# A change to a kernel

A Trainium2 kernel in raw Bass. Each change is traced through the code before it is run; then its result is given, and at the end why.

## The inputs

From the reference program:

~~~python
kernel_name = 'mk_seq_postln_d2_jaxref_r4_2edb25'
~~~

The reference program's inputs, by name, type and shape:

~~~text
L0_attn_x: float32 [2, 2048, 256]
L0_attn_qkv_w: float32 [768, 256]
L0_attn_qkv_b: float32 [768]
L0_attn_proj_w: float32 [256, 256]
L0_attn_proj_b: float32 [256]
L0_ffn_Wq: float32 [256, 256]
L0_ffn_routers: float32 [255, 256]
L0_ffn_leaf_keys: float32 [256, 256]
L0_ffn_leaf_values: float32 [256, 256]
L0_ffn_Wout_w: float32 [256, 256]
L0_ffn_Wout_b: float32 [256]
L1_attn_w_attn: float32 [256, 768]
L1_attn_w_proj: float32 [256, 256]
L1_attn_embk: float32 [256, 16]
L1_attn_embv: float32 [256, 16]
L1_ffn_Win: float32 [256, 64]
L1_ffn_bin_: float32 [64]
L1_ffn_W1: float32 [64, 16]
L1_ffn_b1: float32 [64, 16]
L1_ffn_W2: float32 [64, 16]
L1_ffn_b2: float32 [64]
L1_ffn_Wout: float32 [64, 256]
L1_ffn_bout: float32 [256]
~~~

## The kernel

This version passes the check below. Parts that the changes do not touch are left out, as marked.

~~~python
from contextlib import ExitStack
import concourse.bass as bass
from concourse import mybir
ALU = mybir.AluOpType
ACT = mybir.ActivationFunctionType
AX_X = mybir.AxisListType.X
F32 = mybir.dt.float32
BF16 = mybir.dt.bfloat16
I32 = mybir.dt.int32
P = 128
B, N, C = 2, 2048, 256
H, D = 16, 16
TOKENS = B * N
TILES = TOKENS // P
BT = N // P
QUAD = 4
NQUAD = H // QUAD
PASSES = B * NQUAD
DP = 32
BLK = 512
UNITS = N // BLK
SPLIT_Q = (0, 0, 1, 1, 0, 2)
SPLIT_K = (0, 1, 0, 1, 2, 0)
SROWS = len(SPLIT_Q) * D
# ... lines 25 to 28 left out
class Chain:
    def __init__(self, eng, sem):
        self.eng, self.sem, self.base, self.n = eng, sem, 1, 0
        eng.sem_inc(sem, 1)
    def turn(self, it, per):
        self.base, self.n = self.start + it * per, 0
    def enter(self):
        self.start = self.base + self.n
    def leave(self, turns, per):
        assert self.n == per, (self.n, per)
        self.base, self.n = self.start + turns * per, 0
    def did(self, ins):
        ins.then_inc(self.sem, 1)
        self.n += 1
    def settle(self, passed=None):
        if passed is not None:
            wait_apart(self.eng, self.sem, self.base + self.n, passed)
        else:
            self.eng.wait_ge(self.sem, self.base + self.n)
    def step(self, ins):
        self.did(ins)
        self.settle()
# ... lines 51 to 53 left out
def qkv_stage(nc, sem, pre, rope, ident, X, src, QKS, VS, kept=None):
# ... lines 55 to 69 left out
    with ExitStack() as c:
        sb = lambda name, shape, dt=F32: c.enter_context(nc.sbuf_tensor(pre + name, shape, dt))
        ps = lambda name, shape: c.enter_context(nc.psum_tensor(pre + name, shape, F32))
# ... lines 73 to 76 left out
        PARTS = [sb(f"PARTS{i}", [P, 3, 4, 4 * P], BF16) for i in range(2)]
        MINUS = sb("MINUS", [P, P], BF16)
        v_rows = lambda n: VST[n // 2 % 2][:, :, n % 2, :].rearrange("p q (h e) -> p q h e", h=QUAD)
        if rope:
            BIAS = sb("BIAS", [P, 3 * C])
# ... lines 82 to 86 left out
            table = lambda i, n: TAB[i][:, n, :].rearrange("p (a f) -> p a f", a=2).unsqueeze(2).broadcast_to([P, 2, H, D])
        else:
            EK, EV = sb("EK", [P, D]), sb("EV", [P, D])
# ... lines 90 to 93 left out
        part = lambda n, s: PARTS[n // 4 % 2][:, s, :, n % 4 * P:(n % 4 + 1) * P]
# ... lines 95 to 97 left out
        def _(sp):
            if rope:
                x_v = src["x"].rearrange("b (n p) c -> p (b n) c", p=P)
                load_x = lambda g: sp.dma_start(X[:, X_CUTS[g]:X_CUTS[g + 1], :], x_v[:, X_CUTS[g]:X_CUTS[g + 1], :]).then_inc(x_loaded[g], 16)
                sp.dma_start(ident[:, :], src["ident"]).then_inc(ident_loaded, 16)
                load_x(0)
            sp.dma_start(W[:, :, :], src["w"].rearrange("(k p) n -> p k n", p=P)).then_inc(w_loaded, 16)
            if rope:
                sp.dma_start(BIAS[:, :], src["bias"].partition_broadcast(P)).then_inc(tables_loaded, 16)
# ... lines 107 to 110 left out
            else:
                sp.dma_start(EK[:, :], src["ek"][MAXPOS - 1].partition_broadcast(P)).then_inc(tables_loaded, 16)
                sp.dma_start(EV[:, :], src["ev"][MAXPOS - 1].partition_broadcast(P)).then_inc(tables_loaded, 16)
                for g in range(4):
                    sp.dma_start(kept[:, 8 * g:8 * g + 8, :], X[:, 8 * g:8 * g + 8, :]).then_inc(x_kept, 16)
            for n in range(T + 4):
                if n < T and n % 2:
                    b, j = n // BT, n % BT - 1
# ... lines 119 to 121 left out
                if m >= 0 and m % 4 == 3:
                    b, t0, u = m // BT, (m % BT - 3) * P, m // 4 % 2
                    sp.wait_ge(lo_ready, m + 1)
                    for ch in range(4):
                        dst = QKS[b, ch // 2, :, (ch % 2) * P:(ch % 2 + 1) * P, t0:t0 + 4 * P]
                        sp.dma_start(dst.rearrange("s f t -> f s t"), PARTS[u][:, :, ch, :]).then_inc(qk_stored[u], 16)
# ... lines 128 to 137 left out
        def _(pe):
            def xt(n):
# ... lines 140 to 146 left out
                for k in range(2):
                    ins = nc.tensor.transpose(pXT[:, k * P:(k + 1) * P], X[:, n, k * P:(k + 1) * P], ident[:, :])
# ... lines 149 to 164 left out
            def turn(n):
# ... lines 166 to 168 left out
                for ch in range(4):
                    ins = nc.tensor.matmul(pT[n % 3][:, ch * P:(ch + 1) * P], QKR[n % 2][:, ch * P:(ch + 1) * P], ident[:, :], start=(ch == 0), stop=(ch == 3), skip_group_check=True)
                ins.then_inc(turned, 1)
            def take_hi_off(n):
# ... lines 173 to 175 left out
                nc.tensor.matmul(turned_of(n), MINUS[:, :], part(n, 0), start=False, stop=True, skip_group_check=True).then_inc(hi_off, 1)
# ... lines 177 to 187 left out
        def _(act):
            def copy_xt(n):
# ... lines 190 to 192 left out
                nc.scalar.activation(xT[n % 2][:, :, :], pXT[:, 0:C].rearrange("p (k t) -> p k t", k=2), ACT.Copy).then_inc(xt_copied, 1)
            def first_part(n):
# ... lines 195 to 197 left out
                nc.scalar.activation(part(n, 0), turned_of(n), ACT.Copy).then_inc(hi_ready, 1)
            def second_part(n):
                act.wait_ge(hi_off, n + 1)
                nc.scalar.activation(part(n, 1), turned_of(n), ACT.Copy).then_inc(mid_ready, 1)
            if rope:
                act.wait_ge(ident_loaded, 16)
            nc.scalar.activation(MINUS[:, :], ident[:, :], ACT.Copy, scale=-1.0).then_inc(minus_made, 1)
            copy_xt(0)
            for n in range(T + 3):
                if n + 1 < T:
                    copy_xt(n + 1)
                if 2 <= n < T + 2:
                    first_part(n - 2)
                if n >= 3:
                    second_part(n - 3)
        @block.vector
        def _(dve):
            dve.wait_ge(vst_set, 2)
            for i in range(2):
                nc.vector.memset(VST[i][:, :, :, :].rearrange("p q j (h e) -> p (q j h) e", h=QUAD)[:, :, D:D + 1], 1.0).then_inc(vst_set, 1)
            dve.wait_ge(tables_loaded, 16 * N_TABLES)
            dve.wait_ge(vst_set, 4)
            def rotate(n):
                dve.wait_ge(qkv_ready, n + 1)
                if n >= 4 and n % 2 == 0:
                    dve.wait_ge(v_stored[n // 2 % 2], 16 * (n // 4))
                pv = pV[n % 2][:, 0:C].rearrange("p (q h d) -> p q h d", q=NQUAD, h=QUAD)
                vst = v_rows(n)[:, :, :, 0:D]
                if rope:
                    nc.vector.tensor_tensor(QKB[n % 2][:, :], pQK[n % 2][:, :], BIAS[:, 0:512], ALU.add).then_inc(qk_taken, 1)
                    nc.vector.tensor_tensor(vst, pv, BIAS[:, 512:768].rearrange("p (q h d) -> p q h d", q=NQUAD, h=QUAD), ALU.add).then_inc(v_taken, 1)
                    dve.wait_ge(qk_taken, n + 1)
                    if n:
                        dve.wait_ge(rot_ready, 2 * n)
                    nc.vector.tensor_tensor(halves(T12), halves(QKB[n % 2]), table(0, n), ALU.mult).then_inc(products, 1)
                    nc.vector.tensor_tensor(halves(T34), halves(QKB[n % 2]), table(1, n), ALU.mult).then_inc(products, 1)
                    if n >= 2:
                        dve.wait_ge(turned, n - 1)
                    dve.wait_ge(products, 2 * n + 1)
                    nc.vector.tensor_tensor(pairs(QKR[n % 2])[:, :, 0], pairs(T12)[:, :, 0], pairs(T12)[:, :, 1], ALU.subtract).then_inc(rot_ready, 1)
                    dve.wait_ge(products, 2 * n + 2)
                    nc.vector.tensor_tensor(pairs(QKR[n % 2])[:, :, 1], pairs(T34)[:, :, 0], pairs(T34)[:, :, 1], ALU.add).then_inc(rot_ready, 1)
                else:
                    if n >= 2:
                        dve.wait_ge(turned, n - 1)
                    nc.vector.tensor_copy(QKR[n % 2][:, 0:C], pQK[n % 2][:, 0:C]).then_inc(rot_ready, 1)
                    heads = lambda t: t[:, :].unsqueeze(1).broadcast_to([P, H, D])
                    nc.vector.scalar_tensor_tensor(out=QKR[n % 2][:, C:2 * C].rearrange("p (h d) -> p h d", h=H), in0=pQK[n % 2][:, C:2 * C].rearrange("p (h d) -> p h d", h=H),
                                                   scalar=float(D) ** -0.5, in1=heads(EK), op0=ALU.mult, op1=ALU.add).then_inc(rot_ready, 1)
                    nc.vector.tensor_tensor(vst, pv, EV[:, :].unsqueeze(1).unsqueeze(1).broadcast_to([P, NQUAD, QUAD, D]), ALU.add).then_inc(v_taken, 1)
            def third_part(n):
                dve.wait_ge(mid_ready, n + 1)
                nc.vector.tensor_tensor(part(n, 2), turned_of(n), part(n, 1), ALU.subtract).then_inc(lo_ready, 1)
            for n in range(T + 3):
                if n < T:
                    rotate(n)
                if n >= 3:
                    third_part(n - 3)
HALF = 64
LEAD_STEPS = 5
def stack_slice(g, high):
    if g < 4:
        base, step = (HALF, 4) if high else (0, 4)
        return slice(base + g, base + HALF, step)
    base = 32 if high else HALF
# ... lines 263 to 271 stand in the diff
    v_loaded = [sem(pre + f"v_loaded{i}") for i in range(2)]
    PARTS = len(SPLIT_Q)
    S_TILES, ST_BANKS, PTS = 2, 3, 4
    units = [(quad, b, I) for quad in range(NQUAD) for b in range(B) for I in range(UNITS)]
    NU, NS = len(units), len(units) * BT
    def unit_scores(u):
# ... lines 278 to 297 stand in the diff
        KS = [sb(f"KS{i}", [P, QUAD, N], BF16) for i in range(2)]
        QS = [sb(f"QS{i}", [P, QUAD, BLK], BF16) for i in range(4)]
# ... lines 300 to 308 stand in the diff
        block = c.enter_context(nc.Block())
        def key_loads(eng, pair):
            quad, b = pair // B, pair % B
            for high in range(2):
                for g in range(PARTS):
                    feats = slice((quad * QUAD + 2 * high) * D, (quad * QUAD + 2 * high + 2) * D)
                    eng.dma_start(KS[pair % 2][stack_slice(g, high), 2 * high:2 * high + 2, :],
                                  QKS[b, 1, SPLIT_K[g], feats, :].rearrange("(h d) t -> d h t", d=D)).then_inc(k_loaded[pair % 2], 16)
        @block.sync
        def _(sp):
# ... lines 319 to 325 stand in the diff
                        part = QKS[b, 0, SPLIT_Q[g], feats, I * BLK:(I + 1) * BLK]
                        sp.dma_start(QS[u % 4][stack_slice(g, high), 2 * high:2 * high + 2, :],
# ... lines 328 to 334 stand in the diff
                if pair >= 2:
# ... lines 336 to 346 stand in the diff
            sp.wait_ge(set_up, 8)
            store_rows(0)
            for u in range(NU):
                if u + 3 < NU:
                    load_queries(u + 3)
                if u % UNITS == 0 and u // UNITS + 1 < NU // UNITS:
                    load_keys(u // UNITS + 1)
                    load_values(u // UNITS + 1)
                if u == 0:
                    for t, d in fetch:
                        sp.dma_start(t, d).then_inc(fetched, 16)
                if u + 1 < NU:
                    store_rows(u + 1)
        @block.gpsimd
        def _(pool):
            for i in range(2):
                pool.memset(KS[i][0:32, 2:4, :], 1.0).then_inc(set_up, 1)
                pool.memset(KS[i][SROWS:SROWS + 2, 0:2, :], 1.0).then_inc(set_up, 1)
            for i in range(4):
# ... lines 366 to 414 stand in the diff
                        pe.wait_ge(o_copied, u)
                for h in range(QUAD):
# ... lines 417 to 487 stand in the diff
RS_SLOTS, PS_SLOTS = 4, 6
def stack_rows(g):
    return slice(g, SROWS, len(SPLIT_K))
def unit_list():
    return [(quad, b, I) for quad in range(NQUAD) for b in range(B) for I in range(UNITS)]
def key_steps(u, I):
    band_only = list(range(4 * I + 1, 4 * I + 4))
    mixed = [j for j in range(4 * I - 2, 4 * I + 1) if j >= 0]
    far_only = list(range(0, 4 * I - 2))
    out = []
    for j in band_only + mixed + far_only:
        lo = max(0, j - 4 * I)
        out.append((u, "key", j, lo, min(4, max(lo, j + 3 - 4 * I))))
    return out + [(u, "rel", k, 0, 4) for k in range(2)]
def relative_attention_stage(nc, sem, pre, ident, AO, QKS, VS, RS, PS, src, finished):
    item_ready, item_taken = sem(pre + "item_ready"), sem(pre + "item_taken")
    st_ready, exp_done, pv_done = sem(pre + "st_ready"), sem(pre + "exp_done"), sem(pre + "pv_done")
    max_ready, pb_done, m_loaded = sem(pre + "max_ready"), sem(pre + "pb_done"), sem(pre + "m_loaded")
    o_copied, o_inverse, dve_chain = sem(pre + "o_copied"), sem(pre + "o_inverse"), sem(pre + "dve_chain")
    set_up, setup_loaded, set_pe = sem(pre + "set_up"), sem(pre + "setup_loaded"), sem(pre + "set_pe")
    pads, stacked = sem(pre + "pads"), sem(pre + "stacked")
    r_stored = [sem(pre + f"r_stored{i}") for i in range(4)]
    r_loaded = [sem(pre + f"r_loaded{i}") for i in range(8)]
    p_stored = [sem(pre + f"p_stored{i}") for i in range(4)]
    p_loaded = [sem(pre + f"p_loaded{i}") for i in range(4)]
    q_loaded = [sem(pre + f"q_loaded{i}") for i in range(4)]
    k_loaded = [sem(pre + f"k_loaded{i}") for i in range(2)]
    v_loaded = [sem(pre + f"v_loaded{i}") for i in range(2)]
    BANKS, PTS, RBS = 3, 3, 4
    units = unit_list()
    NU = len(units)
    steps = [s for u in range(NU) for s in key_steps(u, units[u][2])]
    first_step = [min(i for i, s in enumerate(steps) if s[0] == u) for u in range(NU)]
    last_step = [max(i for i, s in enumerate(steps) if s[0] == u) for u in range(NU)]
    last_band = [max(i for i, s in enumerate(steps) if s[0] == u and s[1] == "key" and s[4] > s[3]) for u in range(NU)]
    last_far = [max(i for i, s in enumerate(steps) if s[0] == u and s[1] == "key" and s[4] < 4) for u in range(NU)]
    exps_at, total = [], 0
    for s in steps:
        each = (s[4] > s[3]) + (s[4] < 4)
        exps_at.append((total + each, total + 2 * each))
        total += 2 * each
    tile_in = lambda u, t: 4 * units[u][2] + t
    band_tiles = lambda u, t: min(tile_in(u, t) + 1, 3)
    far_chunks = lambda u, t: max(0, (tile_in(u, t) - 2 + 3) // 4)
    band_cols = lambda u, t: slice(BAND - P * band_tiles(u, t), BAND)
    def period_items(p):
        scores = [[("s", p + 1, t, (h, ch)) for h in range(QUAD) for ch in range(far_chunks(p + 1, t))]
                  + [("b", p + 1, t, h) for h in range(QUAD)] for t in range(4)] if -1 <= p < NU - 1 else [[]] * 4
        rels = [[("r", p + 2, t, hp) for hp in range(2)] for t in range(4)] if -2 <= p < NU - 2 else [[]] * 4
        m = [("m", p + 1, 0, 0)] if -1 <= p < NU - 1 else []
        return scores[0] + scores[1] + rels[0] + scores[2] + rels[1] + scores[3] + m + rels[2] + rels[3]
    lead = period_items(-2) + period_items(-1)
    at_step = [[[], [], []] for _ in steps]
    probs_after = [[] for _ in steps]
    for u in range(NU):
        items, n = period_items(u), 3 * (last_step[u] - first_step[u] + 1)
        for k, item in enumerate(items):
            slot = k * n // len(items)
            at_step[first_step[u] + slot // 3][slot % 3].append(item)
            if item[0] == "b" and item[3] == QUAD - 1:
                probs_after[min(first_step[u] + slot // 3 + 1, last_step[u])].append((item[1], item[2]))
        if u:
            at_step[first_step[u] + 2][0].insert(0, ("o", u - 1, 0, 0))
    tail = [("o", NU - 1, 0, 0)]
    order = lead + [item for at in at_step for part in at for item in part] + tail
    number = {item: i for i, item in enumerate(order)}
    ps_slot, slot_before, taken = {}, {}, {}
    for g in range(4 * NU):
# ... lines 556 to 559 left out
    with ExitStack() as c:
        sb = lambda name, shape, dt=F32: c.enter_context(nc.sbuf_tensor(pre + name, shape, dt))
        ps = lambda name, shape: c.enter_context(nc.psum_tensor(pre + name, shape, F32))
        KS = [sb(f"KS{i}", [SROWS + 2, QUAD, N], BF16) for i in range(2)]
        QS = [sb(f"QS{i}", [SROWS + 2, QUAD, BLK], BF16) for i in range(4)]
        V = [sb(f"V{i}", [P, BT, QUAD * DP]) for i in range(2)]
        PT = [sb(f"PT{i}", [P, QUAD, BLK]) for i in range(PTS)]
        RB = [sb(f"RB{i}", [P, QUAD, MAXPOS]) for i in range(RBS)]
        BD = [sb(f"BD{i}", [P, QUAD, BAND]) for i in range(8)]
        REL = [sb(f"REL{i}", [P, QUAD, MAXPOS]) for i in range(4)]
        OT = [sb(f"OT{i}", [P, BLK]) for i in range(2)]
        MX = [sb(f"MX{i}", [P, QUAD, 5]) for i in range(2)]
        NEG, NHI, NLO = sb("NEG", [P, QUAD]), sb("NHI", [P, QUAD], BF16), sb("NLO", [P, QUAD], BF16)
        MR = [sb(f"MR{i}", [P, QUAD, 4]) for i in range(2)]
        MT, REC = sb("MT", [16, 2, P], BF16), sb("REC", [P, 4, QUAD])
        EK, EV, EKL, EVL = sb("EK", [P, 2, D]), sb("EV", [P, 2, D]), sb("EKL", [P, D]), sb("EVL", [P, D])
        EVR = sb("EVR", [P, 2, DP])
        ES = sb("ES", [SROWS, MAXPOS], BF16)
        ET = [PT[0][0:D, i, 0:P].bitcast(BF16) for i in range(3)]
        EREST = PT[1][0:D, 0, 0:MAXPOS]
        PAD = BD[7]
        pS = [ps(f"pS{i}", [P, 512]) for i in range(BANKS)]
        pST = [ps(f"pST{i}", [P, 2, 512]) for i in range(2)]
# ... lines 583 to 585 left out
        def _(sp):
            def load_queries(u):
                quad, b, I = units[u]
                if u >= 4:
                    sp.wait_ge(st_ready, 2 * (last_far[u - 4] + 1))
                for g in range(len(SPLIT_Q)):
                    part = QKS[b, 0, SPLIT_Q[g], quad * QUAD * D:(quad + 1) * QUAD * D, I * BLK:(I + 1) * BLK]
                    sp.dma_start(QS[u % 4][stack_rows(g), :, :], part.rearrange("(h d) t -> d h t", d=D)).then_inc(q_loaded[u % 4], 16)
            def load_keys(pair):
                quad, b = pair // B, pair % B
                if pair >= 2:
                    sp.wait_ge(st_ready, 2 * (last_far[4 * pair - 5] + 1))
                for g in range(len(SPLIT_K)):
                    part = QKS[b, 1, SPLIT_K[g], quad * QUAD * D:(quad + 1) * QUAD * D, :]
                    sp.dma_start(KS[pair % 2][stack_rows(g), :, :], part.rearrange("(h d) t -> d h t", d=D)).then_inc(k_loaded[pair % 2], 16)
            def load_values(pair):
                quad, b = pair // B, pair % B
                if pair >= 2:
                    sp.wait_ge(pv_done, last_step[4 * pair - 5] + 1)
                sp.dma_start(V[pair % 2][:, :, :], VS[b, quad, :, :, :]).then_inc(v_loaded[pair % 2], 16)
            def store_bias(u, t):
                g = 4 * u + t
                sp.wait_ge(item_taken, number[("r", u, t, 1)] + 1)
# ... lines 609 to 611 left out
            def load_bias(u, t):
                g = 4 * u + t
                sp.wait_ge(r_stored[g % 4], 16 * (g // 4 + 1))
                if u >= 2:
                    sp.wait_ge(st_ready, 2 * (last_band[u - 2] + 1))
# ... lines 617 to 626 left out
            def load_rel(u, t):
                g = 4 * u + t
                sp.wait_ge(p_stored[g % 4], 16 * (g // 4 + 1))
                if u:
                    sp.wait_ge(st_ready, 2 * (last_step[u - 1] + 1))
# ... lines 632 to 634 left out
            def store_rows(u):
                sp.wait_ge(item_taken, number[("m", u, 0, 0)] + 1)
                for part in range(2):
                    sp.dma_start(QS[u % 4][SROWS + part:SROWS + part + 1, :, :], MT[:, part, :]).then_inc(m_loaded, 16)
# ... lines 639 to 645 left out
            sp.wait_ge(set_up, 2)
# ... lines 647 to 652 left out
            sp.wait_ge(set_up, 10)
# ... lines 654 to 657 left out
            for p in range(-2, NU):
# ... lines 659 to 661 left out
                if -1 <= p < NU - 3:
                    load_queries(p + 3)
                if p >= 0 and p % 4 == 1 and p // 4 + 1 < NU // 4:
# ... lines 665 to 689 left out
        def _(pool):
            for n, (t, value) in enumerate(((PAD[:, :, 0:P], BIG), (PAD[:, :, P:2 * P], 0.0), (KS[0][SROWS:SROWS + 2, :, :], 1.0),
                                            (KS[1][SROWS:SROWS + 2, :, :], 1.0), (EVR[:, :, :], 0.0))):
                if n:
                    pool.wait_ge(set_up, n)
                pool.memset(t, value).then_inc(set_up, 1)
# ... lines 696 to 698 left out
        def _(pe):
            pe.wait_ge(set_up, 6)
# ... lines 701 to 704 left out
            def do_item(item):
                kind, u, t, k = item
                n, pair = number[item], u // 4
                bank = pS[n % BANKS]
                if n >= BANKS:
                    pe.wait_ge(item_taken, n - BANKS + 1)
                q_of = lambda h: QS[u % 4][0:SROWS, h, t * P:(t + 1) * P]
                if kind == "r":
                    if t == 0 and k == 0:
                        pe.wait_ge(q_loaded[u % 4], 16 * len(SPLIT_Q) * (u // 4 + 1))
                    for e in range(2):
                        ins = nc.tensor.matmul(bank[:, e * MAXPOS:(e + 1) * MAXPOS], q_of(2 * k + e), ES[:, :], start=True, stop=True)
                elif kind == "s":
                    h, ch = k
                    if u % 4 == 0:
                        pe.wait_ge(k_loaded[pair % 2], 16 * len(SPLIT_K) * (pair // 2 + 1))
                    lo, hi = ch * 512, min(ch * 512 + 512, (tile_in(u, t) - 2) * P)
                    ins = nc.tensor.matmul(bank[:, 0:hi - lo], q_of(h), KS[pair % 2][0:SROWS, h, lo:hi], start=True, stop=True)
                elif kind == "b":
                    if u % 4 == 0:
                        pe.wait_ge(k_loaded[pair % 2], 16 * len(SPLIT_K) * (pair // 2 + 1))
                    nb = band_tiles(u, t)
                    lo = (tile_in(u, t) + 1 - nb) * P
                    ins = nc.tensor.matmul(bank[:, 0:nb * P], q_of(k), KS[pair % 2][0:SROWS, k, lo:lo + nb * P], start=True, stop=True)
                elif kind == "m":
                    pe.wait_ge(max_ready, 4 * u + 4)
                    ins = nc.tensor.transpose(bank[0:16, 0:P], MR[u % 2][:, :, :].rearrange("p h t -> p (h t)"), ident[:, :])
                else:
                    pe.wait_ge(o_copied, u + 1)
                    for tt in range(4):
                        ins = nc.tensor.transpose(bank[:, tt * P:(tt + 1) * P], OT[u % 2][:, tt * P:(tt + 1) * P], ident[:, :])
                ins.then_inc(item_ready, 1)
            def scores(s, hh):
                u, kind, j, lo, f0 = steps[s]
                pair = u // 4
                if s:
                    pe.wait_ge(exp_done, exps_at[s - 1][hh])
                if hh == 0 and kind == "key" and f0 < 4:
                    pe.wait_ge(m_loaded, 32 * (u + 1))
                for h in (2 * hh, 2 * hh + 1):
# ... lines 745 to 747 left out
                    for t in range(lo, f0):
                        g = 4 * u + t
                        if kind == "rel":
                            if hh == 0 and h == 0 and j == 0:
                                pe.wait_ge(p_loaded[g % 4], 16 * (g // 4 + 1))
                            part = REL[g % 4][:, h, j * P:(j + 1) * P]
                        else:
# ... lines 755 to 757 left out
                            part = BD[g % 8][:, h, c0:c0 + P]
                        ins = nc.tensor.transpose(out[:, t * P:(t + 1) * P], part, ident[:, :])
                ins.then_inc(st_ready, 1)
            def values(s):
                u, kind, j, lo, f0 = steps[s]
# ... lines 763 to 787 left out
        def _(act):
# ... lines 789 to 793 left out
            def probs(u, t):
                g = 4 * u + t
                act.wait_ge(max_ready, g + 1)
                for h in range(QUAD):
                    part = BD[g % 8][:, h, band_cols(u, t)]
# ... lines 799 to 818 left out
        def _(dve):
# ... lines 820 to 831 left out
            def do_item(item):
                kind, u, t, k = item
                n, g = number[item], 4 * u + t
                bank = pS[n % BANKS]
                dve.wait_ge(item_ready, n + 1)
                if kind == "r":
                    if g >= RBS and k == 0:
                        dve.wait_ge(r_stored[g % 4], 16 * (g // 4))
                    nc.vector.tensor_copy(RB[g % RBS][:, 2 * k:2 * k + 2, :], bank[:, :].rearrange("p (h j) -> p h j", h=2)).then_inc(item_taken, 1)
                elif kind == "s":
                    h, cc = k
                    width = min(512, (tile_in(u, t) - 2) * P - cc * 512)
                    nc.vector.tensor_reduce(MX[g % 2][:, h, 3 - cc:4 - cc], bank[:, 0:width], AX_X, ALU.max).then_inc(item_taken, 1)
                elif kind == "b":
                    cols, far = band_cols(u, t), far_chunks(u, t)
                    if k == 0:
                        dve.wait_ge(r_loaded[g % 8], 16 * (g // 8 + 1))
                    part = BD[g % 8][:, k, cols]
                    nc.vector.tensor_tensor_reduce(part, bank[:, 0:P * band_tiles(u, t)], part, 1.0, -3.0e38,
                                                   ALU.add, ALU.max, MX[g % 2][:, k, 4:5]).then_inc(item_taken, 1)
                    if k == QUAD - 1:
                        dve.wait_ge(item_taken, n + 1)
                        ch.step(nc.vector.tensor_reduce(NEG[:, :], MX[g % 2][:, :, 4 - far:5], AX_X, ALU.max, negate=True))
                        ch.step(nc.vector.tensor_copy(NHI[:, :], NEG[:, :]))
                        ch.step(nc.vector.tensor_tensor(NLO[:, :], NEG[:, :], NHI[:, :], ALU.subtract))
                        nc.vector.tensor_tensor(MR[u % 2][:, :, t], NHI[:, :], NLO[:, :], ALU.add).then_inc(max_ready, 1)
                elif kind == "m":
                    if u:
                        dve.wait_ge(m_loaded, 32 * u)
                    ch.step(nc.vector.tensor_copy(MT[:, 0, :], bank[0:16, 0:P]))
                    nc.vector.tensor_tensor(MT[:, 1, :], bank[0:16, 0:P], MT[:, 0, :], ALU.subtract).then_inc(item_taken, 1)
                else:
                    quad, b, I = units[u]
                    o = bank[:, :].rearrange("p (t h e) -> p t h e", t=4, h=QUAD)
                    dve.wait_ge(item_taken, n)
                    nc.vector.reciprocal(REC[:, :, :].unsqueeze(3), o[:, :, :, D:D + 1]).then_inc(o_inverse, 1)
                    dve.wait_ge(o_inverse, u + 1)
                    tile0 = b * BT + 4 * I
                    dst = AO[:, tile0:tile0 + 4, quad * QUAD * D:(quad + 1) * QUAD * D].rearrange("p t (h d) -> p t h d", h=QUAD)
                    nc.vector.tensor_tensor(dst, o[:, :, :, 0:D], REC[:, :, :].unsqueeze(3).broadcast_to([P, 4, QUAD, D]), ALU.mult).then_inc(item_taken, 1)
# ... lines 872 to 898 left out
def project_stage(nc, sem, pre, ident, X, AO, w_dram, bias_dram, kept=None):
    xs_ready, xt_ready, xt_copied = sem(pre + "xs_ready"), sem(pre + "xt_ready"), sem(pre + "xt_copied")
    y_ready, y_taken, bias_added = sem(pre + "y_ready"), sem(pre + "y_taken"), sem(pre + "bias_added")
    passed = sem("passed")
    inverse_done, half_done = sem(pre + "inverse_done"), sem(pre + "half_done")
    loaded, stats_done, root_done, dve_chain = sem(pre + "loaded"), sem(pre + "stats_done"), sem(pre + "root_done"), sem(pre + "dve_chain")
# ... lines 905 to 909 left out
    with ExitStack() as c:
        sb = lambda name, shape, dt=F32: c.enter_context(nc.sbuf_tensor(pre + name, shape, dt))
        ps = lambda name, shape: c.enter_context(nc.psum_tensor(pre + name, shape, F32))
        W = sb("W", [P, 2, C])
        BIAS = sb("BIAS", [P, C]) if bias_dram is not None else None
# ... lines 915 to 1010 left out
def middle_stage(nc, sem, pre, ident, X, AO, wt, fetched, QKS, VS, kept):
# ... lines 1012 to 1025 left out
    PROJ, OUT, LOGITS, LEAF_T, X2_T, QKV, TURN, HALVES = 1, 7, 3, 6, 8, 9, 10, 11
# ... lines 1027 to 1030 left out
    with ExitStack() as c:
        sb = lambda name, shape, dt=F32: c.enter_context(nc.sbuf_tensor(pre + name, shape, dt))
        ps = lambda name, shape: c.enter_context(nc.psum_tensor(pre + name, shape, F32))
# ... lines 1034 to 1045 left out
        PARTS = [sb(f"PARTS{i}", [P, 3, 4, 4 * P], BF16) for i in range(2)]
# ... lines 1047 to 1049 left out
        part = lambda n, s: PARTS[n // 4 % 2][:, s, :, n % 4 * P:(n % 4 + 1) * P]
# ... lines 1051 to 1053 left out
        def _(sp):
            for p in range(PERIODS + 1):
# ... lines 1056 to 1065 left out
                if n >= 0 and n % 4 == 3:
                    b, t0, u = n // BT, (n % BT - 3) * P, n // 4 % 2
                    sp.wait_ge(lo_ready, n + 1)
                    for ch in range(4):
                        dst = QKS[b, ch // 2, :, (ch % 2) * P:(ch % 2 + 1) * P, t0:t0 + 4 * P]
# ... lines 1071 to 1241 left out
        def _(dve):
# ... lines 1243 to 1267 left out
            def add(s, n):
# ... lines 1269 to 1330 left out
def mlp_stage(nc, sem, pre, ident, X, src, out):
    xs_ready, bias_added, xt_ready, xt_copied = sem(pre + "xs_ready"), sem(pre + "bias_added"), sem(pre + "xt_ready"), sem(pre + "xt_copied")
# ... lines 1333 to 1338 left out
    loaded, stats_done, root_done, dve_chain = sem(pre + "loaded"), sem(pre + "stats_done"), sem(pre + "root_done"), sem(pre + "dve_chain")
# ... lines 1340 to 1352 left out
    with ExitStack() as c:
        sb = lambda name, shape, dt=F32: c.enter_context(nc.sbuf_tensor(pre + name, shape, dt))
        ps = lambda name, shape: c.enter_context(nc.psum_tensor(pre + name, shape, F32))
# ... lines 1356 to 1372 left out
        pS, pG = ps("pS", [P, 512]), ps("pG", [P, 512])
# ... lines 1374 to 1401 left out
        def _(pe):
# ... lines 1403 to 1430 left out
            def reduce(g, ck):
# ... lines 1432 to 1435 left out
                rows = slice(32 * (ck % 4), 32 * (ck % 4) + 32)
                nc.tensor.matmul(pG[rows, :], W2[:, ck, :], HID[ck][:, :], start=(ck < 4), stop=(ck >= 4),
                                 tile_position=(0, 32 * (ck % 4)), skip_group_check=True).then_inc(chunk_added, 1)
# ... lines 1439 to 1546 left out
def build(nc, a, out):
    with ExitStack() as ctx:
        semaphores = {}
        cleared = []
        def sem(name):
            if name not in semaphores:
                semaphores[name] = cleared.pop() if cleared else ctx.enter_context(nc.semaphore(name))
            return semaphores[name]
        sb = lambda name, shape, dt=F32: ctx.enter_context(nc.sbuf_tensor(name, shape, dt))
        dram = lambda name, shape, dt=F32: nc.dram_tensor(name, shape, dt, kind="Internal").ap()
        ident = sb("ident", [P, P])
        AO = sb("AO", [P, TILES, C])
# ... lines 1559 to 1563 left out
        with nc.sbuf_tensor("X", [P, TILES, C], F32) as X:
            qkv_stage(nc, sem, "a_", True, ident, X,
                      dict(w=a["L0_qkv_wT"], bias=a["L0_attn_qkv_b"], tables=(a["rope_even"], a["rope_odd"]),
                           ident=a["identity"], x=a["L0_attn_x"]), QKS0, VS0)
# ... lines 1568 to 1570 left out
            with ExitStack() as weights:
                wt, fetch = {}, []
                for name, shape, d in (("BC", [P, C], spread(a["L0_attn_proj_b"])), ("WP", [P, 2, C], halves(a["L0_proj_wT"])),
# ... lines 1574 to 1577 left out
                    wt[name] = weights.enter_context(nc.sbuf_tensor("w_" + name, shape, F32))
                    fetch.append((wt[name][tuple(slice(None) for _ in shape)], d))
                fetched = sem("fetched")
# ... lines 1581 to 1588 left out
        with nc.sbuf_tensor("Y", [P, TILES, C], F32) as Y:
# ... lines 1590 to 1602 left out
    row = 32 * (m // 8 % 4) + 8 * (m // 32) + m % 8
# ... lines 1604 to 1637 left out
~~~

## The check

Each version is built for the chip and then run in the instruction-level simulator with its race detector on. The run must end, and the outputs must be finite and agree with the reference within bounds. A version can fail by a data race, a semaphore race, a deadlock, NaN or inf, wrong values, a read of memory that it has not written, or a refusal by the build. The simulator fills memory that was never written with NaN and refuses most reads of bytes that still belong to an earlier tile.

## Change 1, to the kernel above

~~~diff
--- before.py
+++ after.py
@@ -263,9 +263,9 @@
     return slice(base + g - 4, base + 32, 2)
 def full_attention_stage(nc, sem, pre, ident, AO, QKS, VS, finished, X, BIAS, fetch, fetched):
     item_ready, item_taken = sem(pre + "item_ready"), sem(pre + "item_taken")
-    max_ready, m_loaded, dve_chain = sem(pre + "max_ready"), sem(pre + "m_loaded"), sem(pre + "dve_chain")
-    st_ready, exp_done, pv_done = sem(pre + "st_ready"), sem(pre + "exp_done"), sem(pre + "pv_done")
-    o_copied, o_inverse, set_up = sem(pre + "o_copied"), sem(pre + "o_inverse"), sem(pre + "set_up")
+    max_ready, m_loaded, max_steps = sem(pre + "max_ready"), sem(pre + "m_loaded"), sem(pre + "max_steps")
+    st_ready, st_taken, pv_done = sem(pre + "st_ready"), sem(pre + "st_taken"), sem(pre + "pv_done")
+    o_copied, o_inverse, o_written, set_up = sem(pre + "o_copied"), sem(pre + "o_inverse"), sem(pre + "o_written"), sem(pre + "set_up")
     bias_added = sem(pre + "bias_added")
     q_loaded = [sem(pre + f"q_loaded{i}") for i in range(4)]
     k_loaded = [sem(pre + f"k_loaded{i}") for i in range(2)]
@@ -278,20 +278,18 @@
         return [("s", u, t, (p, ch)) for t in range(4) for p in range(2) for ch in range(N // BLK)]
     per_step = len(unit_scores(0)) // BT
     ahead = LEAD_STEPS * per_step
-    lead = unit_scores(0) + [("m", 0, 0, 0)] + unit_scores(1)[:ahead]
-    stream = [item for u in range(1, NU) for item in unit_scores(u)][ahead:]
-    at_step = []
+    order = [item for u in range(NU) for item in unit_scores(u)]
+    lead, stream = order[:BT * per_step + ahead], order[BT * per_step + ahead:]
+    number = {item: i for i, item in enumerate(order)}
+    last_of = lambda u: number[unit_scores(u)[-1]]
+    extra = lambda s: ([("o", s // BT - 1)] if s >= BT and s % BT == 3 else []) + \
+                      ([("m", s // BT + 1)] if s // BT + 1 < NU and s % BT == BT - LEAD_STEPS + 1 else [])
+    ring = [("m", 0)]
     for s in range(NS):
-        u, j = s // BT, s % BT
-        items = stream[s * per_step:(s + 1) * per_step]
-        if u and j == 3:
-            items.append(("o", u - 1, 0, 0))
-        if u + 1 < NU and j == BT - LEAD_STEPS + 1:
-            items.append(("m", u + 1, 0, 0))
-        at_step.append(items)
-    tail = [("o", NU - 1, 0, 0)]
-    order = lead + [item for items in at_step for item in items] + tail
-    number = {item: i for i, item in enumerate(order)}
+        ring += [(s, h) for h in range(QUAD)] + extra(s)
+    ring.append(("o", NU - 1))
+    place = {use: i for i, use in enumerate(ring)}
+    after_unit = lambda u: place[BT * u + BT - 1, QUAD - 1] + 1
     with ExitStack() as c:
         sb = lambda name, shape, dt=F32: c.enter_context(nc.sbuf_tensor(pre + name, shape, dt))
         ps = lambda name, shape: c.enter_context(nc.psum_tensor(pre + name, shape, F32))
@@ -300,9 +298,10 @@
         V = [sb(f"V{i}", [P, BT, QUAD * DP]) for i in range(2)]
         PT = [sb(f"PT{i}", [P, QUAD, BLK]) for i in range(PTS)]
         OT = [sb(f"OT{i}", [P, BLK]) for i in range(2)]
+        OC = [sb(f"OC{i}", [P, BLK]) for i in range(2)]
         MX = [sb(f"MX{i}", [P, 16, 4]) for i in range(2)]
-        NEG, NHI, NLO = sb("NEG", [P, 16]), sb("NHI", [P, 16], BF16), sb("NLO", [P, 16], BF16)
-        MR, MT, REC = sb("MR", [P, 16]), sb("MT", [16, 2, P], BF16), sb("REC", [P, 4, QUAD])
+        HALVES, MAX, NHI = sb("HALVES", [P, 16, 2]), sb("MAX", [P, 16]), sb("NHI", [P, 16], BF16)
+        MR, MT, REC = sb("MR", [P, 2, 16]), sb("MT", [32, P], BF16), sb("REC", [P, 4, QUAD])
         pS = [ps(f"pS{i}", [P, 2, 512]) for i in range(S_TILES)]
         pST = [ps(f"pST{i}", [P, 512]) for i in range(ST_BANKS)]
         pO = ps("pO", [P, 512])
@@ -319,7 +318,7 @@
             def load_queries(u):
                 quad, b, I = units[u]
                 if u >= 4:
-                    sp.wait_ge(st_ready, QUAD * BT * (u - 3))
+                    sp.wait_ge(st_ready, after_unit(u - 4))
                 for high in range(2):
                     for g in range(PARTS):
                         feats = slice((quad * QUAD + 2 * high) * D, (quad * QUAD + 2 * high + 2) * D)
@@ -328,7 +327,7 @@
                                      part.rearrange("(h d) t -> d h t", d=D)).then_inc(q_loaded[u % 4], 16)
             def load_keys(pair):
                 if pair >= 2:
-                    sp.wait_ge(st_ready, QUAD * BT * UNITS * (pair - 1))
+                    sp.wait_ge(st_ready, after_unit(UNITS * (pair - 1) - 1))
                 key_loads(sp, pair)
             def load_values(pair):
                 quad, b = pair // B, pair % B
@@ -336,11 +335,11 @@
                     sp.wait_ge(pv_done, BT * UNITS * (pair - 1))
                 sp.dma_start(V[pair % 2][:, :, :], VS[b, quad, :, :, :]).then_inc(v_loaded[pair % 2], 16)
             def store_rows(u):
-                sp.wait_ge(item_taken, number[("m", u, 0, 0)] + 1)
+                sp.wait_ge(st_taken, place["m", u] + 1)
                 for high in range(2):
                     for part in range(2):
                         row = part if high else SROWS + part
-                        sp.dma_start(QS[u % 4][row:row + 1, 2 * high:2 * high + 2, :], MT[8 * high:8 * high + 8, part, :]).then_inc(m_loaded, 16)
+                        sp.dma_start(QS[u % 4][row:row + 1, 2 * high:2 * high + 2, :], MT[16 * part + 8 * high:16 * part + 8 * high + 8, :]).then_inc(m_loaded, 16)
             for u in range(3):
                 load_queries(u)
             load_values(0)
@@ -366,49 +365,67 @@
                 pool.memset(QS[i][0:32, 2:4, :], 0.0).then_inc(set_up, 1)
             for done in finished:
                 pool.sem_clear(done)
-            pool.wait_ge(fetched, 16 * len(fetch))
-            for n in range(TILES):
-                nc.gpsimd.tensor_tensor(X[:, n, :], X[:, n, :], BIAS[:, :], ALU.add).then_inc(bias_added, 1)
-            pool.wait_ge(bias_added, TILES)
+            for u in range(NU):
+                pool.wait_ge(item_taken, last_of(u) + 1)
+                if u:
+                    pool.wait_ge(st_ready, place["m", u - 1] + 1)
+                nc.gpsimd.tensor_tensor(HALVES[:, :, :], MX[u % 2][:, :, 0:2], MX[u % 2][:, :, 2:4], ALU.max).then_inc(max_steps, 1)
+                pool.wait_ge(max_steps, 4 * u + 1)
+                nc.gpsimd.tensor_tensor(MAX[:, :], HALVES[:, :, 0], HALVES[:, :, 1], ALU.max).then_inc(max_steps, 1)
+                pool.wait_ge(max_steps, 4 * u + 2)
+                nc.gpsimd.tensor_scalar(NHI[:, :], MAX[:, :], -1.0, None, ALU.mult).then_inc(max_steps, 1)
+                pool.wait_ge(max_steps, 4 * u + 3)
+                nc.gpsimd.tensor_copy(MR[:, 0, :], NHI[:, :]).then_inc(max_steps, 1)
+                pool.wait_ge(max_steps, 4 * u + 4)
+                nc.gpsimd.tensor_tensor(MR[:, 1, :], NHI[:, :], MAX[:, :], ALU.add).then_inc(max_ready, 1)
+                if u == 0:
+                    pool.wait_ge(fetched, 16 * len(fetch))
+                    for n in range(TILES):
+                        nc.gpsimd.tensor_tensor(X[:, n, :], X[:, n, :], BIAS[:, :], ALU.add).then_inc(bias_added, 1)
+                    pool.wait_ge(bias_added, TILES)
         @block.tensor
         def _(pe):
             def do_item(item):
-                kind, u, t, k = item
+                kind, u, t, (p, chunk) = item
                 n, pair = number[item], u // UNITS
                 bank = pS[n % S_TILES]
                 if n >= S_TILES:
                     pe.wait_ge(item_taken, n - S_TILES + 1)
-                if kind == "s":
-                    p, chunk = k
-                    if t == 0 and k == (0, 0):
-                        pe.wait_ge(q_loaded[u % 4], 32 * PARTS * (u // 4 + 1))
-                        pe.wait_ge(k_loaded[pair % 2], 32 * PARTS * (pair // 2 + 1))
-                    for e in range(2):
-                        rows, h = slice(HALF * e, HALF * e + HALF), p + 2 * e
-                        ins = nc.tensor.matmul(bank[:, e, :], QS[u % 4][rows, h, t * P:(t + 1) * P], KS[pair % 2][rows, h, chunk * BLK:(chunk + 1) * BLK],
-                                               start=True, stop=True, tile_position=(HALF * e, 0))
-                elif kind == "m":
-                    pe.wait_ge(max_ready, u + 1)
-                    ins = nc.tensor.transpose(bank[0:16, 0, 0:P], MR[:, :], ident[:, :])
-                else:
-                    pe.wait_ge(o_copied, u + 1)
-                    for t in range(4):
-                        ins = nc.tensor.transpose(bank[:, 0, t * P:(t + 1) * P], OT[u % 2][:, t * P:(t + 1) * P], ident[:, :])
+                if t == 0 and p == 0 and chunk == 0:
+                    pe.wait_ge(q_loaded[u % 4], 32 * PARTS * (u // 4 + 1))
+                    pe.wait_ge(k_loaded[pair % 2], 32 * PARTS * (pair // 2 + 1))
+                for e in range(2):
+                    rows, h = slice(HALF * e, HALF * e + HALF), p + 2 * e
+                    ins = nc.tensor.matmul(bank[:, e, :], QS[u % 4][rows, h, t * P:(t + 1) * P], KS[pair % 2][rows, h, chunk * BLK:(chunk + 1) * BLK],
+                                           start=True, stop=True, tile_position=(HALF * e, 0))
                 ins.then_inc(item_ready, 1)
+            def free_bank(use):
+                n = place[use]
+                if n >= ST_BANKS:
+                    pe.wait_ge(st_taken, n - ST_BANKS + 1)
+                return pST[n % ST_BANKS]
+            def turn_max(u):
+                bank = free_bank(("m", u))
+                pe.wait_ge(max_ready, u + 1)
+                nc.tensor.transpose(bank[0:32, 0:P], MR[:, :, :].rearrange("p a c -> p (a c)"), ident[:, :]).then_inc(st_ready, 1)
+            def turn_out(u):
+                bank = free_bank(("o", u))
+                pe.wait_ge(o_copied, u + 1)
+                for t in range(4):
+                    ins = nc.tensor.transpose(bank[:, t * P:(t + 1) * P], OT[u % 2][:, t * P:(t + 1) * P], ident[:, :])
+                ins.then_inc(st_ready, 1)
             def score(s, h):
                 u, j = s // BT, s % BT
-                n = QUAD * s + h
+                bank = free_bank((s, h))
                 if j == 0 and h == 0:
                     pe.wait_ge(m_loaded, 64 * (u + 1))
-                if n >= ST_BANKS:
-                    pe.wait_ge(exp_done, n - ST_BANKS + 1)
                 rows = slice(0, SROWS + 2 if h < 2 else P)
-                nc.tensor.matmul(pST[n % ST_BANKS][:, :], KS[u // UNITS % 2][rows, h, j * P:(j + 1) * P], QS[u % 4][rows, h, :],
+                nc.tensor.matmul(bank[:, :], KS[u // UNITS % 2][rows, h, j * P:(j + 1) * P], QS[u % 4][rows, h, :],
                                  start=True, stop=True).then_inc(st_ready, 1)
             def values(s):
                 u, j = s // BT, s % BT
                 pair = u // UNITS
-                pe.wait_ge(exp_done, QUAD * (s + 1))
+                pe.wait_ge(st_taken, place[s, QUAD - 1] + 1)
                 if j == 0:
                     pe.wait_ge(v_loaded[pair % 2], 16 * (pair // 2 + 1))
                     if u:
@@ -417,71 +434,86 @@
                     ins = nc.tensor.matmul(pO[DP * h:DP * (h + 1), :], V[pair % 2][:, j, DP * h:DP * (h + 1)], PT[s % PTS][:, h, :],
                                            start=(j == 0), stop=(j == BT - 1), tile_position=(0, DP * h))
                 ins.then_inc(pv_done, 1)
-            for item in lead:
+            for n, item in enumerate(lead):
                 do_item(item)
+                if n == last_of(0) + 2:
+                    turn_max(0)
             pe.wait_ge(set_up, 8)
             for s in range(NS):
                 for h in range(3):
                     score(s, h)
-                for item in at_step[s]:
+                for item in stream[s * per_step:(s + 1) * per_step]:
                     do_item(item)
                 score(s, 3)
+                for kind, u in extra(s):
+                    turn_max(u) if kind == "m" else turn_out(u)
                 if s:
                     values(s - 1)
             values(NS - 1)
-            for item in tail:
-                do_item(item)
+            turn_out(NU - 1)
         @block.scalar
         def _(act):
             def take_o(u):
                 act.wait_ge(pv_done, BT * (u + 1))
                 if u >= 2:
-                    act.wait_ge(item_ready, number[("o", u - 2, 0, 0)] + 1)
+                    act.wait_ge(st_ready, place["o", u - 2] + 1)
                 nc.scalar.activation(OT[u % 2][:, :], pO[:, :], ACT.Copy).then_inc(o_copied, 1)
+            def take_max(u):
+                n = place["m", u]
+                act.wait_ge(st_ready, n + 1)
+                if u:
+                    act.wait_ge(m_loaded, 64 * u)
+                nc.scalar.activation(MT[:, :], pST[n % ST_BANKS][0:32, 0:P], ACT.Copy).then_inc(st_taken, 1)
+            def take_out(u):
+                n = place["o", u]
+                act.wait_ge(st_ready, n + 1)
+                if u >= 2:
+                    act.wait_ge(o_written, u - 1)
+                nc.scalar.activation(OC[u % 2][:, :], pST[n % ST_BANKS][:, :], ACT.Copy).then_inc(st_taken, 1)
             key_loads(act, 0)
+            take_max(0)
             for s in range(NS):
                 if s >= PTS:
                     act.wait_ge(pv_done, s - PTS + 1)
                 for h in range(QUAD):
-                    act.wait_ge(st_ready, QUAD * s + h + 1)
-                    nc.scalar.activation(PT[s % PTS][:, h, :], pST[(QUAD * s + h) % ST_BANKS][:, :], ACT.Exp).then_inc(exp_done, 1)
+                    n = place[s, h]
+                    act.wait_ge(st_ready, n + 1)
+                    nc.scalar.activation(PT[s % PTS][:, h, :], pST[n % ST_BANKS][:, :], ACT.Exp).then_inc(st_taken, 1)
+                for kind, u in extra(s):
+                    take_max(u) if kind == "m" else take_out(u)
                 if s % BT == 0 and s:
                     take_o(s // BT - 1)
             take_o(NU - 1)
+            take_out(NU - 1)
         @block.vector
         def _(dve):
-            ch = Chain(dve, dve_chain)
             def do_item(item):
-                kind, u, t, k = item
+                kind, u, t, (p, chunk) = item
                 n = number[item]
-                bank = pS[n % S_TILES]
                 dve.wait_ge(item_ready, n + 1)
-                if kind == "s":
-                    p, chunk = k
-                    part = MX[u % 2][:, :, :].rearrange("p (e r t) c -> p e r t c", e=2, r=2)[:, :, p, t, chunk:chunk + 1]
-                    nc.vector.tensor_reduce(part, bank[:, :, :], AX_X, ALU.max).then_inc(item_taken, 1)
-                    if t == 3 and k == (1, N // BLK - 1):
-                        dve.wait_ge(item_taken, n + 1)
-                        ch.step(nc.vector.tensor_reduce(NEG[:, :], MX[u % 2][:, :, :], AX_X, ALU.max, negate=True))
-                        ch.step(nc.vector.tensor_copy(NHI[:, :], NEG[:, :]))
-                        ch.step(nc.vector.tensor_tensor(NLO[:, :], NEG[:, :], NHI[:, :], ALU.subtract))
-                        nc.vector.tensor_tensor(MR[:, :], NHI[:, :], NLO[:, :], ALU.add).then_inc(max_ready, 1)
-                elif kind == "m":
-                    if u:
-                        dve.wait_ge(m_loaded, 64 * u)
-                    ch.step(nc.vector.tensor_copy(MT[:, 0, :], bank[0:16, 0, 0:P]))
-                    nc.vector.tensor_tensor(MT[:, 1, :], bank[0:16, 0, 0:P], MT[:, 0, :], ALU.subtract).then_inc(item_taken, 1)
-                else:
-                    quad, b, I = units[u]
-                    o = bank[:, 0, :].rearrange("p (t h e) -> p t h e", t=4, h=QUAD)
-                    dve.wait_ge(item_taken, n)
-                    nc.vector.reciprocal(REC[:, :, :].unsqueeze(3), o[:, :, :, D:D + 1]).then_inc(o_inverse, 1)
-                    dve.wait_ge(o_inverse, u + 1)
-                    tile0 = b * BT + 4 * I
-                    dst = AO[:, tile0:tile0 + 4, quad * QUAD * D:(quad + 1) * QUAD * D].rearrange("p t (h d) -> p t h d", h=QUAD)
-                    nc.vector.tensor_tensor(dst, o[:, :, :, 0:D], REC[:, :, :].unsqueeze(3).broadcast_to([P, 4, QUAD, D]), ALU.mult).then_inc(item_taken, 1)
-            for item in order:
+                if u >= 2 and t == 0 and p == 0 and chunk == 0:
+                    dve.wait_ge(max_ready, u - 1)
+                part = MX[u % 2][:, :, :].rearrange("p (e r t) c -> p e r t c", e=2, r=2)[:, :, p, t, chunk:chunk + 1]
+                nc.vector.tensor_reduce(part, pS[n % S_TILES][:, :, :], AX_X, ALU.max).then_inc(item_taken, 1)
+            def divide(u):
+                quad, b, I = units[u]
+                o = OC[u % 2][:, :].rearrange("p (t h e) -> p t h e", t=4, h=QUAD)
+                dve.wait_ge(st_taken, place["o", u] + 1)
+                if u:
+                    dve.wait_ge(o_written, u)
+                nc.vector.reciprocal(REC[:, :, :].unsqueeze(3), o[:, :, :, D:D + 1]).then_inc(o_inverse, 1)
+                dve.wait_ge(o_inverse, u + 1)
+                tile0 = b * BT + 4 * I
+                dst = AO[:, tile0:tile0 + 4, quad * QUAD * D:(quad + 1) * QUAD * D].rearrange("p t (h d) -> p t h d", h=QUAD)
+                nc.vector.tensor_tensor(dst, o[:, :, :, 0:D], REC[:, :, :].unsqueeze(3).broadcast_to([P, 4, QUAD, D]), ALU.mult).then_inc(o_written, 1)
+            for item in lead:
                 do_item(item)
+            for s in range(NS):
+                for item in stream[s * per_step:(s + 1) * per_step]:
+                    do_item(item)
+                if s >= BT and s % BT == 5:
+                    divide(s // BT - 1)
+            divide(NU - 1)
 BIG = -1.0e30
 BAND = 3 * P
 RPITCH = 4 * P
~~~

### Trace

1. The hunks in order.
- Semaphores: `dve_chain` and `exp_done` go; `max_steps`, `st_taken` and `o_written` come.
- Schedule: the s/m/o order splits into `order` (scores only, on `pS`) and `ring` (scores, m, o, on `pST`).
- Tiles: `OC` x2, `HALVES` and `MAX` are new; `NEG` and `NLO` go; `MR` is [P,2,16], `MT` is [32,P].
- SP: reuse waits become `after_unit`; `store_rows` waits on `st_taken`.
- Pool: a five-op max chain per unit.
- PE: `free_bank`, `turn_max`, `turn_out`.
- ACT: `take_max`, `take_out`.
- DVE: only reduces and `divide`.

2. Constants. NU = 32, NS = 512, 32 items per unit, `per_step` = 2, `ahead` = 10. So `lead` is items 0..41 and step s takes items 42+2s and 43+2s. Step 511 would begin at 1064, past 1023; the last items fall at step 490 (1022, 1023) and later slices are empty. Every item is issued once on both PE and DVE.

3. Ring order. `ring` is m0 = 0, step 0 heads = 1..4, and so on. m1 follows step 12's heads (49..52) as 53. Step 15 head 3 is 65, `after_unit(0)` = 66. o0 comes after step 19. PE issues heads 0..2, items, head 3, then `extra(s)`; ACT issues four exps, then `extra(s)`. Both match the ring. The last o is appended and PE issues it after `values(511)`. `st_ready` and `st_taken` each rise once per place, so place + 1 is the right count.

4. PSUM. `pS` takes 4 banks, `pST` 3, `pO` 1: 8 in all. Place n waits `st_taken` >= n-2, meaning n-3, the same bank's last user, has been read. ACT alone reads `pST`, and DVE alone reads `pS` behind `item_taken` >= n-1. The Trainium skill's PSUM page requires guarding by bank; each bank has one reader under a completion count. No collision.

5. Max chain data. Pool waits `item_taken` >= 32(u+1), after all reduces of unit u. HALVES takes columns 0:2 against 2:4, MAX then both halves: the max over four chunks. Each Pool op waits for its predecessor: 4u+1, 4u+2, 4u+3, 4u+4. This meets the Pool rule about cores. All operands are SBUF, so GpSimd may touch them.

6. Chain reuse. Could HALVES, MAX, NHI or MR be overwritten early? For u >= 1 Pool waits `st_ready >= place["m", u-1] + 1`. That transpose waited `max_ready >= u`, so the last op of unit u-1, which reads NHI and MAX, had finished, and MR has been read. MX: DVE at unit u's first item waits `max_ready >= u-1`, which covers unit u-2, the former user of the slot. Closed.

7. Sign of the low part. Before, the rows added to NHI + (NEG - NHI) = -max. Now row 1 is `NHI + MAX`, the negative of the old low part. Does this give wrong values? The rows multiply ones in KS, so the sum is -max + 2(NHI + MAX), twice the bf16 rounding error of max. It is one constant per query for every key. The ones column of V, which provides `o[..., D]`, sums the same exps, so division cancels it. The exponent may exceed 0 by about max/128 at most, far from overflow. No visible change beyond rounding.

8. Layout. MR flattened is a*16 + c, c = (e r t). PE writes 32 rows, 16*part + 8*high + 4r + t. `store_rows` takes 8 rows from 16*part + 8*high into heads 2*high + r, tokens t*128: 8x128 = 1x2x512 elements. Correct. ACT casts to bf16: row 0 is already bf16-exact.

9. MT. `take_max(u)` waits `m_loaded` >= 64u, all four DMAs of unit u-1. `store_rows(u)` starts only after `st_taken` of m,u, so the count cannot be met by later DMAs. PE waits 64(u+1) at the unit's first score. SP waits `set_up` 8 before `store_rows(0)`.

10. Output path. `take_o(u)` writes OT after `st_ready` of o,u-2. `take_out(u)` writes OC[u%2] after `o_written` >= u-1, that is divide(u-2) done. `divide` waits `o_written` >= u before rewriting REC, and `o_inverse` before the multiply. All reads of OC precede that count. AO slices are distinct per unit.

11. Deadlock at the start. PE runs items 0..33, then `turn_max(0)` waits Pool, which waits `item_taken` 32, which DVE supplies. ACT has queued its key loads before `take_max(0)`. SP `store_rows(0)` follows, then step 0. Pool's unit 1 sits behind `fetched`; SP issues those DMAs before `store_rows(1)`, so no cycle.

12. Middle. Items 62 and 63 come at step 10, `turn_max(1)` at 12. Unit 3's first item, 96, at step 27 needs `max_ready` 2, long given. Step 16: ACT's exp needs `pv_done` 13, and `take_o(0)` needs 16 from `values(15)`, issued by PE at the end of step 16 without needing ACT's copy. `turn_out(0)` at step 19, `take_out(0)` at 19, `divide(0)` after items of step 21: PE's step 22 items depend only on earlier work. SP's `load_queries(4)` waits 66, reached before unit 2 needs its rows. End: `values(511)`, `take_o(31)`, `turn_out(31)`, `take_out(31)`, `divide(31)` in sequence.

13. QS and KS reuse. `after_unit(u-4)` counts the last score; matmuls complete in order, so the earlier row-max matmuls are done too. `load_keys(2)` waits `after_unit(3)`. `values(s)` waits place[s,3]+1, all four exps.

14. Space. AO, X, KS and PT are 32768 bytes each, QS and V 16384 each, OT and OC 4096 each, small tiles about 2 KiB: near 174 KiB decimal of about 212,800 bytes. The hunk adds about 4000. The full weight list is left out, so the total cannot be formed. One semaphore more on net; clearing lists are left out too.

15. Weighing. No fault was found. The riskiest new access is Pool's rewriting of MR and MAX while the previous unit's transpose could be pending; `pool.wait_ge(st_ready, place["m", u - 1] + 1)` closes it. The flipped low part cancels in the division. The remaining doubt is unseen space and semaphore accounting. The forecast is a pass.

Verdict before the run: it passes the check (chance of passing: 87 in 100).

### Result

The version was refused by the build.

~~~text
AssertionError: tensor_tensor on nc.gpsimd: max with in0 dt.float32, in1 dt.float32 and out dt.float32 has no Pool-engine datapath: with a floating-point out the Pool engine runs only pow, or add, subtract and mult on floating-point inputs (neuron-cc: NCC_IBIR766 "the Pool engine only supports pow/add/subtract/mult for float TensorTensor", or NCC_IXCG966 / NCC_IXCG083 when in0 is a 32- or 64-bit integer); use nc.vector.tensor_tensor
  line 1667, in kernel: build(nc, args, out)
  line 1613, in build: full_attention_stage(nc, sem, "b_", ident, AO, QKS0, VS0, finished, X, wt["BC"], fetch, fetched)
  line 359, in full_attention_stage: @block.gpsimd
  line 372, in _: nc.gpsimd.tensor_tensor(HALVES[:, :, :], MX[u % 2][:, :, 0:2], MX[u % 2][:, :, 2:4], ALU.max).then_inc(max_steps, 1)
~~~

## Trying a fix

The message refuses `ALU.max` in a `tensor_tensor` on `nc.gpsimd` with fp32 inputs and output: that engine runs only pow, or add, subtract and mult on floats. The named line writes `HALVES`; change 1 added it. The `MAX` line below has the same slip and would be refused next. The remaining Pool arithmetic is mult and add, with one copy. Step 5 checked memory spaces and waits, not the operation. A repair can take the maximum over four chunks on the Vector engine. The former `tensor_reduce` form does it in one instruction after the unit's last item, behind `item_taken` n+1. It must also wait `max_ready` u before rewriting `MAX`, which Pool reads. Pool keeps the split; `max_steps` then rises three times per unit, and `HALVES` is no longer needed.

~~~diff
--- before.py
+++ after.py
@@ -301,5 +301,5 @@
         OC = [sb(f"OC{i}", [P, BLK]) for i in range(2)]
         MX = [sb(f"MX{i}", [P, 16, 4]) for i in range(2)]
-        HALVES, MAX, NHI = sb("HALVES", [P, 16, 2]), sb("MAX", [P, 16]), sb("NHI", [P, 16], BF16)
+        MAX, NHI = sb("MAX", [P, 16]), sb("NHI", [P, 16], BF16)
         MR, MT, REC = sb("MR", [P, 2, 16]), sb("MT", [32, P], BF16), sb("REC", [P, 4, QUAD])
         pS = [ps(f"pS{i}", [P, 2, 512]) for i in range(S_TILES)]
@@ -367,15 +367,11 @@
                 pool.sem_clear(done)
             for u in range(NU):
-                pool.wait_ge(item_taken, last_of(u) + 1)
                 if u:
                     pool.wait_ge(st_ready, place["m", u - 1] + 1)
-                nc.gpsimd.tensor_tensor(HALVES[:, :, :], MX[u % 2][:, :, 0:2], MX[u % 2][:, :, 2:4], ALU.max).then_inc(max_steps, 1)
-                pool.wait_ge(max_steps, 4 * u + 1)
-                nc.gpsimd.tensor_tensor(MAX[:, :], HALVES[:, :, 0], HALVES[:, :, 1], ALU.max).then_inc(max_steps, 1)
-                pool.wait_ge(max_steps, 4 * u + 2)
+                pool.wait_ge(max_steps, 3 * u + 1)
                 nc.gpsimd.tensor_scalar(NHI[:, :], MAX[:, :], -1.0, None, ALU.mult).then_inc(max_steps, 1)
-                pool.wait_ge(max_steps, 4 * u + 3)
+                pool.wait_ge(max_steps, 3 * u + 2)
                 nc.gpsimd.tensor_copy(MR[:, 0, :], NHI[:, :]).then_inc(max_steps, 1)
-                pool.wait_ge(max_steps, 4 * u + 4)
+                pool.wait_ge(max_steps, 3 * u + 3)
                 nc.gpsimd.tensor_tensor(MR[:, 1, :], NHI[:, :], MAX[:, :], ALU.add).then_inc(max_ready, 1)
                 if u == 0:
@@ -496,4 +492,9 @@
                 part = MX[u % 2][:, :, :].rearrange("p (e r t) c -> p e r t c", e=2, r=2)[:, :, p, t, chunk:chunk + 1]
                 nc.vector.tensor_reduce(part, pS[n % S_TILES][:, :, :], AX_X, ALU.max).then_inc(item_taken, 1)
+                if n == last_of(u):
+                    dve.wait_ge(item_taken, n + 1)
+                    if u:
+                        dve.wait_ge(max_ready, u)
+                    nc.vector.tensor_reduce(MAX[:, :], MX[u % 2][:, :, :], AX_X, ALU.max).then_inc(max_steps, 1)
             def divide(u):
                 quad, b, I = units[u]
~~~

No float maximum stays on Pool. The Vector engine's increment 3u+1 follows `max_ready` u, hence Pool's counted 3u, so the shared counter stays ordered. The new wait closes no cycle: unit u's reduce comes at step 16u-6 for u >= 1, after the preceding unit's maximum was due. Space falls slightly. A refusal of a later Pool instruction, which the first stop hid, remains possible, as does an unseen semaphore or space limit. A pass is expected. Chance of passing: 83 in 100.

The patched version failed with a data race.

~~~text
RaceCondition: Serialization hazard (Pool instruction with Q7 core 0 writing SBUF partitions 96-111 then Pool instruction with Q7 core 6 writing SBUF partitions 96-111): the earlier instruction is Pool instruction #10 and engine Pool is only synchronized with Pool instructions through #6 when the current instruction issues; two Q7 cores both reading, or both writing, the same 16 SBUF partitions at the same time can corrupt data and hang the Pool engine (seen on trn2 hardware). Make the Pool engine wait for the earlier instruction's completion before it issues the current one.
Earlier instruction:
I-2129 :  PL Memset out=[dt.bfloat16@b_KS1_set+786432:[[8192, 2], [1, 4096]]] mode=Const constant=16256  update:S[b_set_up]++1
Current instruction:
[cut]
~~~

### A second try, on top of the first

The first try removed the refused operation: the build now ends, and a second fault shows that it had hidden. The reported memset writes `KS[1][SROWS:SROWS + 2, 0:2, :]`: 786432 is 96 x 8192, so partition 96, with core 0 counted from the operand's start. Core 6 serves partitions 96-111 of a 128-partition instruction. The current instruction is cut, but the first such Pool instruction printed after the memsets is the `NHI` product. Pool is synchronized only through #6, the memset being #10. Before change 1 Pool first waited `fetched`, whose DMAs SP issues after `set_up` 8. Change 1 put the chain in front; its waits follow row-max work that needs no `set_up`. The repair must supply memset completion at unit 0: `set_up` 8, four `KS` plus four `QS` increments.

~~~diff
--- before.py
+++ after.py
@@ -369,4 +369,6 @@
                 if u:
                     pool.wait_ge(st_ready, place["m", u - 1] + 1)
+                else:
+                    pool.wait_ge(set_up, 8)
                 pool.wait_ge(max_steps, 3 * u + 1)
                 nc.gpsimd.tensor_scalar(NHI[:, :], MAX[:, :], -1.0, None, ALU.mult).then_inc(max_steps, 1)
~~~

At unit 0 Pool now waits for all eight of its own memsets before `NHI`, so no core can still be writing partitions 96-97 when core 6 starts. The memsets need nothing from the chain, so no cycle arises, and later units follow in Pool's program order. Chain and bias additions span partitions from 0, each core keeping its own. What remains is a fault in the data or at the stage's end that this race hid; a pass is likely. Chance of passing: 85 in 100.

The patched version passed the check.

The pass bears out both repairs together in the simulator; the first was also run without the second, and that run ended in the race. The patch cures both faults without moving Pool's split back. It gives up part of the move: the maximum returns to the Vector engine, which waits for Pool's last read of `MAX` before it writes the next unit's. The `set_up` wait could equally stand just before Pool's unit loop.

## Why change 1 failed

The rule comes from the build's message: legality on Pool depends on the operation and dtypes as well as on memory. Before the change the maximum was a `tensor_reduce` on `nc.vector`, so no Pool datapath was asked for it.

The second rule is the checker's: two Pool instructions may not let different Q7 cores both read, or both write, the same 16 partitions at once, and program order does not separate them. Before the change, the `fetched` wait supplied that order before Pool's first full-partition instruction.

On a chip. The build refuses this version, so no program exists and nothing reaches a chip.

The trace in hindsight. Step 5 went wrong twice. "All operands are SBUF, so GpSimd may touch them" tested memory and took the ALU operation for granted. The Trainium skill's GPSIMD page advises VectorE for elementwise add, mul and max, as a matter of speed. The printed code gave a reason to ask: in the printed parts of the earlier kernel, the Pool `tensor_tensor` used only `ALU.add`, and the maxima were all on `nc.vector`.

"This meets the Pool rule about cores" tested only the links inside the chain. It left out the memsets that precede the chain in Pool's program; step 9 counted `set_up` for SP alone.

Step 15 ranked the reuse of `MR` and `MAX` as the riskiest access and left doubt only on space and semaphores, so neither fault entered the weighing. The counts recomputed in steps 2 and 3 hold. Step 7 is borne out within the check's bounds: the patched version keeps `NHI + MAX` as the low part and passes.

To carry over. When a change moves elementwise work to `nc.gpsimd`, check each ALU operation with its input and output dtypes against what Pool runs, apart from whether its operands are in SBUF. A floating-point `tensor_tensor` with `ALU.max` is refused there. Then check which earlier Pool instructions the moved work now follows, and whether a wait still separates cores that share partitions.
